# A change to a kernel

A Trainium2 kernel in raw Bass. Each change is traced through the code before it is run; then its result is given, and at the end why.

## The inputs

The reference program's inputs, by name, type and shape:

~~~text
x: float32 [6250, 256]
src: int32 [100000]
dst: int32 [100000]
L0_gnn_W: float32 [512, 256]
L0_gnn_b: float32 [256]
L0_mix_t: float32 [4]
L0_mix_w_qkv: float32 [256, 384]
L0_mix_mem_kv: float32 [2, 4, 32, 4]
L0_mix_w_out: float32 [128, 256]
L0_mix_b_out: float32 [256]
L0_mix_g_out: float32 [256]
L0_mix_g_pre: float32 [256]
L0_ffn_Wr: float32 [256, 8]
L0_ffn_br: float32 [8]
L0_ffn_ln_g: float32 [8, 256]
L0_ffn_ln_b: float32 [8, 256]
L0_ffn_W1: float32 [8, 256, 1024]
L0_ffn_b1: float32 [8, 1024]
L0_ffn_W2: float32 [8, 1024, 256]
L0_ffn_b2: float32 [8, 256]
~~~

## The kernel

This version passes the check below. Parts that the changes do not touch are left out, as marked.

~~~python
from contextlib import ExitStack
import concourse.bass as bass
from concourse import mybir
F32 = mybir.dt.float32
BF16 = mybir.dt.bfloat16
F32R = mybir.dt.float32r
I32 = mybir.dt.int32
U32 = mybir.dt.uint32
ALU = mybir.AluOpType
ACT = mybir.ActivationFunctionType
AX = mybir.AxisListType.X
ds = bass.ds
P = 128
N = 6250
D = 256
DC = D // P
# ... lines 17 to 24 left out
STEP_BLOCK = 8
S_GROUP = 4
# ... lines 27 to 29 left out
BLOCKS = (EFULL + 1 + (NT - 1) + STEP_BLOCK - 1) // STEP_BLOCK
# ... lines 31 to 35 left out
ACCW = D + 2
# ... lines 37 to 41 left out
EXPERTS, HIDDEN = 8, 1024
HC = HIDDEN // P
# ... lines 44 to 54 left out
class Links:
    def __init__(self, eng, sem):
        self.eng, self.sem, self.count = eng, sem, 0
    def after(self, ins):
        self.count = self.count + 1
        ins.then_inc(self.sem, 1)
        self.eng.wait_ge(self.sem, self.count)
def until(eng, sem, value):
    if isinstance(value, int) and value <= 0:
        return
    eng.wait_ge(sem, value)
# ... lines 66 to 82 left out
def build_program(nc, x, src, dst, gnn_W, gnn_b, w_qkv, mem_kv, w_out, b_out, g_out, g_pre,
                  Wr, br, ln_g, ln_b, W1, b1, W2, b2, out):
    ctx = ExitStack()
    with ctx:
# ... lines 87 to 92 left out
        def sem(name):
            return ctx.enter_context(nc.semaphore(name))
# ... lines 95 to 97 left out
        z_d = dram("z_d", (NT * P, D))
# ... lines 99 to 103 left out
        w2hi_d = dram("w2hi_d", (EXPERTS, P, HC * D))
        w2lo_d = dram("w2lo_d", (EXPERTS, P, HC * D))
        moetab_d = dram("moetab_d", (2, P), I32)
        w1s = sb("w1s", [P, EXPERTS * DC * HIDDEN])
        w2s, w2s_r = shared("w2s", [P, EXPERTS * HC * D])
        taken = {"a": 0, "b": 0, "c": 0}
        LATE = EXPERTS * HC * D // 2
        def lend(stage, n):
            at = taken[stage]
            taken[stage] += n
            if stage != "a":
                assert at + n <= EXPERTS * HC * D - LATE
                return w2s[:, LATE + at:LATE + at + n]
            if at + n <= LATE:
                return w2s[:, at:at + n]
            at = max(at, LATE)
            taken[stage] = at + n
            at += NT * KVW - LATE
            assert at + n <= EXPERTS * DC * HIDDEN
            return w1s[:, at:at + n]
        x_all = w1s[:, 0:NT * D].rearrange("p (t d) -> p t d", d=D)
        kv_all = w1s[:, 0:NT * KVW].rearrange("p (t w) -> p t w", w=KVW)
        xn_flat = lend("a", 6 * D)
        xn = [xn_flat[:, 2 * D * h:2 * D * (h + 1)].rearrange("p (t d) -> p t d", d=D) for h in range(LN_BUFS)]
        zs_flat = lend("a", 6 * D)
        zs = [zs_flat[:, 2 * D * h:2 * D * (h + 1)].rearrange("p (t d) -> p t d", d=D) for h in range(LN_BUFS)]
        ring = lend("a", 12 * D + DC * D)
        xnT = [ring[:, 2 * D * h:2 * D * (h + 1)].rearrange("p (t d) -> p t d", d=D) for h in range(LN_BUFS)]
        w_neigh = ring[:, 12 * D:12 * D + DC * D].rearrange("p (c d) -> p c d", c=DC)
        w_kv = lend("a", DC * 2 * HID).rearrange("p (c d) -> p c d", c=DC)
        headmask = lend("a", HID)
        w_outs = lend("a", D)
        mkT = lend("a", HID)[0:MEM]
        mv1 = lend("a", HID + 2)[0:MEM]
        thrL, thrF, Fr, cr, delta = (lend("a", NT) for _ in range(5))
        Lr = lend("a", NT + 1)
        firstlast = lend("a", 2 * EJ)
        ed_flat = lend("a", EJ * 2 * P)
        ed = ed_flat.bitcast(I32).rearrange("p (j k e) -> p j k e", j=EJ, k=2)
        steps_flat = lend("a", STEPS_J * 2 * P)
        steps_e = steps_flat.bitcast(I32).rearrange("p (j k e) -> p j k e", j=STEPS_J, k=2)
        steps_f = ed_flat.rearrange("p (j k e) -> p j k e", j=STEPS_J, k=2)
        ek = zs_flat[:, 0:8 * HID].rearrange("p (t d) -> p t d", t=8)
        kmax, kmaxb, kmaxrow, ctxs, ctxT = (xn_flat[:, k * HID:(k + 1) * HID] for k in range(5))
        xr = xn_flat[:, 3 * D:4 * D]
        acc, acc_r = shared("acc", [P, NT + 1, PAYW])
        acc_flat = acc[:, :, :].rearrange("p t w -> p (t w)")
        edge_tabs, edge_tabs_r = shared("edge_tabs", [P, 2 * P * STEPS_J])
        srcT, dstT = edge_tabs[:, 0:P * STEPS_J].bitcast(I32), edge_tabs[:, P * STEPS_J:2 * P * STEPS_J]
        G = sb("G", [P, STEP_BLOCK, ACCW])
# ... lines 154 to 160 stand in the diff
        BUCKETS = NT + 1
        ones_f, before_f, hot, seen, base, ranks, cum = (S_flat[:, k * P:k * P + n] for k, n in enumerate(
            (P, P, BUCKETS, BUCKETS, BUCKETS, BUCKETS, BUCKETS)))
        sort1 = S_flat[:, 7 * P:8 * P]
        edge, at_i = sort1[:, 0:2].bitcast(I32), sort1[:, 2:4].bitcast(I32)
        tile_i, tile_f, pos_f, row_i, row_f, bad_f = (sort1[:, 4 + k:5 + k] for k in range(6))
        tile_i, row_i = tile_i.bitcast(I32), row_i.bitcast(I32)
        bad, bad_b, flag = sort1[:, 16:19], sort1[:, 20:22].bitcast(BF16), sort1[:, 24:25].bitcast(I32)
        next_first = sort1[:, 26:27].bitcast(I32)
        QW = HC * D // SPLITS
        w2raw, w2hi, w2lo = (w2s[:, k * QW:(k + 1) * QW] for k in range(3))
        w2_parts = W2.rearrange("e (q c p) n -> e q p c n", q=SPLITS, p=P)
        ident = sb("ident", [P, P])
        iota = sb("iota", [P, P])
        before = sb("before", [P, P], BF16)
        ones_b = sb("ones_b", [P, P], BF16)
        xTs = sb("xTs", [P, D])
        mean_var = sb("mean_var", [P, NT, 2])
        r16 = sb("r16", [P, NT])
        rdeg = sb("rdeg", [P, NT])
        brows = sb("brows", [P, D], BF16)
        b1T = sb("b1T", [P, EXPERTS * HC])
        small = sb("small", [P, 200])
        Wr_s = sb("Wr_s", [P, DC, EXPERTS])
        cnt = sb("cnt", [P, EXPERTS], BF16)
        used = [0]
        def tiny(n):
            used[0] += n
            assert used[0] <= 200
            return small[:, used[0] - n:used[0]]
        q_s = lend("b", HID)
        qT_s = lend("b", HID)
        o_s = lend("b", D)
        b_s = lend("b", D)
        u_s = lend("b", D)
        bacc = lend("b", HIDDEN)
        bres = lend("b", D)
        b2s = lend("b", D)
        w_qu = lend("b", DC * (HID + D)).rearrange("p (c n) -> p c n", c=DC)
        bg_bc, bo_bc, go_bc, M2, sB = (lend("b", D) for _ in range(5))
# ... lines 201 to 207 stand in the diff
            n = RT * D
            return [v[:, k * n:(k + 1) * n].rearrange("p (t w) -> p t w", w=D) for k in range(2)]
        ub_first = [w2s[:, LATE - k * FIRST * D:LATE - (k - 1) * FIRST * D].rearrange("p (t w) -> p t w", w=D) for k in (1, 2)]
        ub_low, ub_a, ub_b, ub_acc = ub(w2s[:, 0:2 * RT * D]), ub(lend("c", 2 * RT * D)), ub(lend("c", 2 * RT * D)), ub(acc_flat)
        ub_of = [ub_first, ub_low, ub_a, ub_b, ub_a, ub_b, ub_a, ub_acc, ub_low]
        xT6 = G_flat[:, 0:RT * D].rearrange("p (t w) -> p t w", w=D)
        squares = S_flat.bitcast(BF16)[:, 0:RT * D].rearrange("p (t w) -> p t w", w=D)
        moe_at = [0]
        def inacc(n, flat=acc_flat):
            moe_at[0] += n
            assert moe_at[0] <= (NT + 1) * PAYW
            return flat[:, moe_at[0] - n:moe_at[0]]
        PART = HIDDEN // MOE_PARTS
        acc_r_flat = acc_r[:, :, :].rearrange("p t w -> p (t w)")
        moetab = inacc(2 * P)[0:1, :].bitcast(I32)
        sel = inacc(EXPERTS * P // 2).bitcast(BF16).rearrange("p (e n) -> p e n", n=P)
        xe = [inacc(2 * PAYW).rearrange("p (j w) -> p j w", w=PAYW) for _ in range(2)]
        xhi, xlo = ([inacc(DC * MT, acc_r_flat) for _ in range(2)] for _ in range(2))
        w1hi, w1lo = (inacc(DC * HIDDEN, acc_r_flat).rearrange("p (k n) -> p k n", n=HIDDEN) for _ in range(2))
        w1_end = moe_at[0]
        hhi, hlo = (inacc(HC * MT, acc_r_flat) for _ in range(2))
        b1c = [inacc(HC) for _ in range(2)]
        wid = [inacc(4).rearrange("p (j k) -> p j k", k=2) for _ in range(2)]
        nid = [inacc(2).bitcast(I32) for _ in range(2)]
        raw = [G_flat[:, k * 2 * MT:(k + 1) * 2 * MT] for k in range(2)]
        ys = [G_flat[:, 4 * MT + k * 2 * D:4 * MT + (k + 1) * 2 * D].rearrange("p (j d) -> p j d", d=D) for k in range(2)]
        w2l = [S_r[:, :, :, :].rearrange("p a b n -> p (a b n)"), edge_tabs_r[:, 0:HC * D // 2]]
        pcol = tiny(1)
        pm = tiny(1)
        gpre = tiny(DC)
        svals = tiny(STEPS_J)
        eoff = tiny(EXPERTS)
        iota8 = tiny(EXPERTS)
        padpos = tiny(EXPERTS)
        padpos_i = tiny(EXPERTS).bitcast(I32)
# ... lines 243 to 278 left out
                n *= k
            k = 0 if used3[0] + n <= D else 1
            used3[k] += n
            assert used3[k] <= (D, 2 * P * STEPS_J - RT * PAYW)[k]
            v = small3[k][:, used3[k] - n:used3[k]]
            return v.rearrange("p (a b) -> p a b", b=shape[1]) if len(shape) == 2 else v
        rn, nrm, ss6, ratio, nbias, dl, e2, w1, w2 = (tiny3(RT) for _ in range(9))
        ve, sd, rsd = (tiny3(RT, 2) for _ in range(3))
        st6, lg, mx, ix = tiny3(RT, 6), tiny3(RT, 8), tiny3(RT, 8), tiny3(RT, 8)
        mv, ixf, posf = tiny3(RT, 2), tiny3(RT, 2), tiny3(RT, 2)
        posi = [tiny3(RT, 2).bitcast(I32) for _ in range(2)]
        tile_table = tiny3(2).bitcast(I32)
        padrow = G_flat[:, RT * D:RT * D + PAYW]
        small4 = sb("small4", [P, 6 * RT * EXPERTS])
        oh1, oh2, wv, wt, rk, pp = (small4[:, k * RT * EXPERTS:(k + 1) * RT * EXPERTS].rearrange("p (t e) -> p t e", e=EXPERTS)
                                    for k in range(6))
        picked = sb("picked", [P, RT, EXPERTS], BF16)
        dcnt = sb("dcnt", [P, EXPERTS])
        bank = [ctx.enter_context(nc.psum_tensor(f"bank{i}", [P, 512], F32)) for i in range(8)]
        x_bank, z_bank = bank[0:LN_BUFS], bank[LN_BUFS:2 * LN_BUFS]
        names = """consts_pool consts_dve kv_weights_in kv_weights acc_zeroed weights_in neigh_in dve_links act_links sort_links edges_written edges_in
            unsorted_mm unsorted_ready edges_kept row_in row_hot row_rank row_pos row_out bases_mm edges_in_again
            var_ready ln_sd ln_ready xn_ready xnT_mm xnT_ready z_mm z_ready z_copied
            sd_ready rstd_ready sel_ready qu_weights
            cmp_ready counts_ready ecol_ready step_rows_out drow_in steps_in stepsf_ready stepT_ready tables_ready
            s_built p_ready acc_done waits_passed
            xa_norm xaT_mm xa_ready xa_out kv_mm kv_act kv_dve kmaxT km_ready kmaxrowT kmaxrow_ready mk_exp ek_sub ek_exp ctx_mm
            ctx_ready ctxT_mm ctxT_ready M2_mm M2_ready
            xb_in sb_in s_made qu_mm qu_evac q_sub q_exp q_ready qT_mm qT_sb o_mm o_evac o_nrm bu_ready bu_out u_out
            w1_in w2raw_in w2_split w2_out bf_mm bf_evac fold_done b1_mm late_free w2_in
            y_ready nrm_ready x1_ready ve_ready sd_done scale_ready pay_x xT_mm xT_ready
            lg_mm pick_ready e2_ready rank_mm pay_ready
            mtab_cnt mtab_ready mtab_out moetab_in zrows
            pads_out xT2_mm xs_ready xe_free w1hi_ready w1_ready h_mm h_hi h_split l2_done ys_ready y_add""".split()
        s = {n: sem(n) for n in names}
# ... lines 314 to 320 stand in the diff
        def scattered_by(g):
            return 32 * sum(GROUP_LEN[g % 2:g + 1:2])
        SCATTERED = [scattered_by(GROUPS - 1 - (GROUPS - 1 - h) % 2) for h in range(2)]
        W1_FREE = [g for g in range(GROUPS) if GROUP_AT[g] * PAYW < w1_end][-1]
        def part(it, half):
            return 2 * it + half if it else 1
        x_t = x[0:(NT - 1) * P, :].rearrange("(t p) d -> p t d", p=P)
        z_t = z_d.rearrange("(t p) d -> p t d", p=P)
        bu_t = bu_d.rearrange("t p d -> p t d")
        out_t = out.rearrange("(t p) d -> p t d", p=P)
        def moe_tiles(eng, links, body):
            def two(turn):
                body(2 * turn, 0)
                body(2 * turn + 1, 1)
            body(-1, 1)
            repeat(eng, links, two, 0, MOE_TILES // 2 - 1)
            body(MOE_TILES - 2, 0)
            body(MOE_TILES - 1, 1)
        def in_range(i, ahead):
            return not isinstance(i, int) or 0 <= i + ahead < MOE_TILES
        def expert_of(eng, t):
            return eng.value_load(moetab[0:1, ds(P + t, 1)], min_val=0, max_val=EXPERTS - 1)
        def w1_part(e, q):
            return w1s[:, ds(e * (DC * HIDDEN), DC * HIDDEN)].rearrange("p (k n) -> p k n", n=HIDDEN)[:, :, q * PART:(q + 1) * PART]
        def tiles_of(n):
            return 2 * n, 1 if n == LN_UNITS - 1 else 2
        def z_taken(eng, n):
            if n >= 0:
                eng.wait_ge(s["z_copied"], n // 2 + 1)
            if n >= 1:
                eng.wait_ge(s["z_ready"], (n + 1) // 2)
        def z_stored(eng):
            for k in range(LN_BUFS):
                eng.wait_ge(z_out[k], 16 * ((LN_UNITS - 1 - k) // LN_BUFS + 1))
        def load_w2(eng, first, end, done):
            for e in range(first, end):
                eng.dma_start(w2s_r[:, e * HC * D:(e + 1) * HC * D].bitcast(F32R), w2hi_d[e]).then_inc(done, 16)
# ... lines 358 to 364 left out
        def _(sp):
            def load_x(n):
                t0, nt = tiles_of(n)
                until(sp, x_in[n % X_AHEAD], 16 * (n // X_AHEAD))
# ... lines 369 to 429 left out
                        W1[ds(e, 1)].rearrange("o (c p) n -> p (o c) n", p=P))
            def store_split(e, q, n):
                sp.wait_ge(s["w2_split"], n + 1)
                for to, frm in ((w2hi_d, w2hi), (w2lo_d, w2lo)):
                    sp.dma_start(to[ds(e, 1), :, q * QW:(q + 1) * QW].rearrange("o p n -> (o p) n"), frm).then_inc(s["w2_out"], 16)
            def io_split(t, q):
                io_b(t)
                n = t - SPLIT_AT
                e = n - q * EXPERTS
                if e > 0:
                    store_split(e - 1, q, n - 1)
                elif q > 0:
                    store_split(EXPERTS - 1, q - 1, n - 1)
                sp.dma_start(w2raw.rearrange("p (c n) -> p c n", n=D),
                             w2_parts[ds(e, 1), q].rearrange("o p c n -> p (o c) n")).then_inc(s["w2raw_in"], 16)
            io_b(0, first=True)
            sp.wait_ge(s["M2_ready"], 1)
            for t in range(1, SPLIT_AT):
                io_load(t, *w1_of(t - 1))
            for t in range(SPLIT_AT, SPLIT_END):
                io_split(t, (t - SPLIT_AT) // EXPERTS)
            io_b(SPLIT_END)
            store_split(EXPERTS - 1, SPLITS - 1, EXPERTS * SPLITS - 1)
            sp.wait_ge(s["w2_out"], 32 * EXPERTS * SPLITS)
            def load_ub(g):
                u, b = (v[:, 0:GROUP_LEN[g], :] for v in ub_of[g])
                t0, nt = GROUP_AT[g], GROUP_LEN[g]
                sp.dma_start(u, bu_t[:, t0:t0 + nt, D:2 * D]).then_inc(pair["u_in"][g % 2], 16)
                sp.dma_start(b, bu_t[:, t0:t0 + nt, 0:D]).then_inc(pair["b_in"][g % 2], 16)
            load_ub(0)
            load_ub(1)
            for t in range(SPLIT_END + 1, NT - 1):
                io_b(t)
            io_b(NT - 1, last=True)
            store_b(NT - 1)
# ... lines 465 to 475 stand in the diff
                            sp.wait_ge(pair["scattered"][k % 2], scattered_by(k))
                    load_ub(g + 2)
            sp.wait_ge(s["mtab_ready"], 1)
            sp.dma_start(moetab_d.rearrange("k p -> p k"), tile_table,
                         allow_slow_non_contiguous=True).then_inc(s["mtab_out"], 16)
            for e in range(EXPERTS):
                r = sp.value_load(padpos_i[0:1, e:e + 1], min_val=0, max_val=PADROW - MT)
                sp.dma_start(bucket_d[ds(r, MT), :].rearrange("(j p) w -> p j w", p=P),
                             padrow.rearrange("p (o w) -> p o w", o=1).to_broadcast([P, 2, PAYW])).then_inc(s["pads_out"], 16)
                if e == 2:
                    sp.wait_ge(s["mtab_out"], 16)
                    sp.dma_start(moetab[0:1, :], moetab_d.rearrange("(o k) p -> o (k p)", o=1)).then_inc(s["moetab_in"], 16)
            sp.wait_ge(s["zrows"], 16 * 3)
            sp.wait_ge(s["pads_out"], 16 * EXPERTS)
            for h in range(2):
                sp.wait_ge(pair["scattered"][h], SCATTERED[h])
            sp.wait_ge(s["moetab_in"], 16)
            def load_xe(t, h, turn):
                r = sp.value_load(moetab[0:1, ds(t, 1)], min_val=0, max_val=PADROW)
                until(sp, s["xe_free"], t - 1)
                sp.dma_start(xe[h], bucket_d[ds(r, MT), :].rearrange("(j p) w -> p j w", p=P)).then_inc(pair["xe_in"][h], 16)
            def load_xes(turn):
                for h in range(2):
                    load_xe(2 * turn + h, h, turn)
            repeat(sp, None, load_xes, 0, MOE_TILES // 2)
            sp.wait_ge(s["y_add"], 16 * 2 * MOE_TILES)
        @block.gpsimd
        def _(pool):
            def iota_f(ap, pattern, base, mult):
                return pool.iota(ap, pattern=pattern, base=base, channel_multiplier=mult, allow_small_or_imprecise_dtypes=True)
            iota_f(iota[:, :], [[1, P]], 0, 0)
            iota_f(pcol, [[0, 1]], 0, 1)
            iota_f(thrL, [[P, NT]], 0, 0)
            iota_f(thrF, [[P, NT]], P, 0)
            iota_f(svals, [[1, STEPS_J]], 0, STEPS_J)
            iota_f(eoff, [[CAP, EXPERTS]], 0, 0)
            iota_f(iota8, [[1, EXPERTS]], 0, 0)
            iota_f(padpos, [[CAP, EXPERTS]], 0, 1)
            iota_f(idcol, [[P, NT]], 0, 1).then_inc(s["consts_pool"], 1)
            def sort_places():
                pool.wait_ge(s["unsorted_ready"], 2)
                with pool.If(pool.value_load(flag[0:1, 0:1], min_val=0, max_val=1) > 0):
                    def place(row):
                        pool.wait_ge(s["row_pos"], row + 1)
                        stand_alone(pool, s["waits_passed"])
                        for k in range(2):
                            pool.indirect_dma_start(out=edges_d.rearrange("r k (e o) -> (r k e) o", o=1),
                                                    out_offset=bass.IndirectOffsetOnAxis(ap=at_i[:, k:k + 1], axis=0),
                                                    in_=edge[:, k:k + 1], in_offset=None).then_inc(s["row_out"], 16)
                    repeat(pool, None, place, 0, EROWS)
                    pool.wait_ge(s["row_out"], 32 * EROWS)
            def step_rows():
                pool.wait_ge(s["ecol_ready"], 1)
                for j in range(STEPS_J):
                    pool.indirect_dma_start(out=steps_e[:, j].rearrange("p k e -> p (k e)"), out_offset=None,
                                            in_=edges_d.rearrange("r k e -> r (k e)"),
                                            in_offset=bass.IndirectOffsetOnAxis(ap=ecol_i[:, j:j + 1], axis=0)
                                            ).then_inc(s["steps_in"], 16)
            sort_places()
            pool.wait_ge(s["edges_written"], 8 * 16)
            step_rows()
# ... lines 537 to 549 stand in the diff
                for tt in range(GROUP_LEN[g]):
                    t = GROUP_AT[g] + tt
                    n = TAIL if t == NT - 1 else P
                    for c in range(2):
                        pool.indirect_dma_start(out=bucket_d[:, :],
                                                out_offset=bass.IndirectOffsetOnAxis(ap=posi[g % 2][0:n, tt, c:c + 1], axis=0),
                                                in_=acc[0:n, t, :], in_offset=None).then_inc(pair["scattered"][g % 2], 16)
            pool.wait_ge(s["late_free"], 1)
            for j in range(2):
                pool.dma_start(bucket_d[PADROW + j * P:PADROW + (j + 1) * P, :], padrow).then_inc(s["zrows"], 16)
            pool.dma_start(out[NT * P:NT * P + P, :], padrow[:, 0:D]).then_inc(s["zrows"], 16)
            pool.wait_ge(s["w2_out"], 32 * EXPERTS * SPLITS)
            w2_after = {1: (2, 3), 2: (7,), 4: (6,), 5: (4, 5), 7: (0, 1)}
            for g in range(GROUPS):
                scatters(g)
                for e in w2_after.get(g, ()):
                    load_w2(pool, e, e + 1, s["w2_in"])
            def load_w2l(t, g):
                e = expert_of(pool, t)
                if not isinstance(t, int) or t > 0:
                    pool.wait_ge(s["l2_done"], MOE_PARTS * t + 2 * g - 2)
                    stand_alone(pool, s["waits_passed"])
                n = HC * D // 2
                pool.dma_start(w2l[g].bitcast(F32R), w2lo_d[ds(e, 1), :, g * n:(g + 1) * n].rearrange("o p n -> (o p) n")
                               ).then_inc(pair["w2l_in"][g], 16)
            def add_y(t, par, j):
                pool.wait_ge(s["ys_ready"], t + 1)
                until(pool, s["y_add"], 16 * (2 * t + j))
                stand_alone(pool, s["waits_passed"])
                pool.indirect_dma_start(out=out[:, :], out_offset=bass.IndirectOffsetOnAxis(ap=nid[par][:, j:j + 1], axis=0),
                                        in_=ys[par][:, j, :], in_offset=None, compute_op=ALU.add).then_inc(s["y_add"], 16)
            for h in range(2):
                pool.wait_ge(pair["scattered"][h], SCATTERED[h])
            pool.wait_ge(s["moetab_in"], 16)
            def moe(i, par):
                for g in range(2):
# ... lines 586 to 593 left out
        def _(act):
# ... lines 595 to 613 left out
            def unit_xn(n):
                t0, nt = tiles_of(n)
                act.wait_ge(s["ln_ready"], n + 1)
                until(act, s["xnT_mm"], n + 1 - LN_BUFS)
# ... lines 618 to 620 left out
            def unit_xnT(n):
# ... lines 622 to 624 left out
                until(act, s["z_mm"], n + 1 - LN_BUFS)
                act.activation(xnT[h][:, 0:nt, :], x_bank[h][:, 0:nt * D].rearrange("p (t d) -> p t d", d=D),
                               ACT.Copy).then_inc(s["xnT_ready"], 1)
            def unit_z(n):
# ... lines 629 to 631 left out
                until(act, z_out[h], 16 * (n // LN_BUFS))
# ... lines 633 to 655 left out
            with act.If(act.value_load(flag[0:1, 0:1], min_val=0, max_val=1) > 0):
# ... lines 657 to 659 left out
                def feed(row):
                    until(act, s["row_out"], 32 * row)
# ... lines 662 to 682 left out
            def late_weights():
                for to, frm in ((w_qu[:, :, HID:HID + D], gnn_W[0:D, :].rearrange("(c p) n -> p c n", p=P)),
# ... lines 685 to 692 left out
                                (bacc[0:EXPERTS, :], b1[:, :]),
# ... lines 694 to 707 left out
            def norm_a(t):
                until(act, s["xaT_mm"], t)
                norm_x(xr, t).then_inc(s["xa_norm"], 1)
            def copy_a(t):
                act.wait_ge(s["xaT_mm"], t + 1)
                until(act, s["kv_mm"], t)
                until(act, s["xa_out"], 16 * t)
# ... lines 715 to 748 left out
            def copy_qT(t):
                act.wait_ge(s["qT_mm"], t + 1)
                until(act, s["o_mm"], t)
# ... lines 752 to 794 left out
            def r_xT(g):
                nt = GROUP_LEN[g]
                until(act, s["lg_mm"], g)
                for half in range((nt + 2) // 3):
                    act.wait_ge(s["xT_mm"], part(g, half))
                    left = min(nt - 3 * half, 3)
                    if left > 2:
                        act.activation(xT6[:, 3 * half + 2, :], bank[2 * half + 1][:, 0:D], ACT.Copy)
                    n = min(left, 2)
                    act.activation(xT6[:, 3 * half:3 * half + n, :], bank[2 * half][:, 0:n * D].rearrange("p (t d) -> p t d", d=D),
# ... lines 805 to 825 left out
            def moe(i, par):
# ... lines 827 to 830 left out
                for q in range(MOE_PARTS):
                    n = MOE_PARTS * (i + 1) + q
                    if in_range(i, 1):
                        act.wait_ge(s["h_mm"], n + 1)
                        until(act, s["h_split"], n - 1)
# ... lines 836 to 843 left out
                    if in_range(i, 1):
                        act.wait_ge(s["act_links"], gelu_done)
                        until(act, s["l2_done"], n - MOE_PARTS + 1)
# ... lines 847 to 852 left out
        def _(dve):
# ... lines 854 to 860 left out
            dve.memset(G[:, :, D:ACCW], 1.0)
# ... lines 862 to 897 left out
            def z_unit(n):
# ... lines 899 to 901 left out
                until(dve, z_out[h], 16 * (n // LN_BUFS))
# ... lines 903 to 963 left out
            def tables():
# ... lines 965 to 967 left out
                for k, thr in ((0, thrL), (1, thrF)):
                    for j in range(EJ):
                        a = dve.tensor_scalar(cmpb[0:EP, k * EJ + j, 0:NT], thr[0:EP], fl[0:EP, k, j:j + 1], None, ALU.is_gt)
# ... lines 971 to 985 left out
                dve.tensor_scalar(ecol_i, ecol, float(EROWS - 1), None, ALU.min)
                dve.tensor_scalar(d128, dcol, float(P), None, ALU.mult).then_inc(s["ecol_ready"], 1)
            for n in range(-2, LN_UNITS + 2):
                if n + 2 < LN_UNITS:
                    stats(n + 2)
                if 0 <= n + 1 < LN_UNITS:
                    scales(n + 1)
                if n >= 2 and n % 2:
                    z_unit(n - 2)
                if n == LN_SORT - 3:
                    sort_check()
                if n == LN_SORT - 1:
                    step_tables()
                if n == LN_SORT + 1:
                    step_counts()
                if n == LN_STEPS:
                    dve.wait_ge(s["steps_in"], 16 * STEPS_J)
                    dve.wait_ge(s["ecol_ready"], 1)
                    dve.tensor_copy(steps_f[:, :, 0, :], steps_e[:, :, 0, :])
                    for j in range(STEPS_J):
                        a = dve.tensor_scalar(steps_f[:, j, 1, :], steps_e[:, j, 1, :], d128[:, j:j + 1], None, ALU.subtract)
                    a.then_inc(s["stepsf_ready"], 1)
                if n in (LN_STEPS + 1, LN_STEPS + 2):
                    k = n - LN_STEPS - 1
                    to = (srcT, dstT)[k][:, :].rearrange("e (p j) -> e j p", j=STEPS_J)
                    dve.wait_ge(s["stepT_ready"], k + 1)
                    for b, j0, j1 in ((6, 0, 4), (7, 4, STEPS_J)):
                        a = dve.tensor_copy(to[:, j0:j1, :], bank[b][:, 0:(j1 - j0) * P].rearrange("e (j p) -> e j p", p=P))
                    a.then_inc(s["tables_ready"], 1)
            L.after(dve.tensor_tensor(rstd1, mean_var[:, :, 1], rstd, ALU.mult))
            L.after(dve.tensor_tensor(rstd1, rstd1, rstd, ALU.mult))
            dve.tensor_scalar(rstd1, rstd1, float(D), None, ALU.mult).then_inc(s["rstd_ready"], 1)
            dve.wait_ge(s["sd_ready"], 1)
            L.after(dve.tensor_scalar(r16[:, :], r16[:, :], TINY, None, ALU.max))
            L.after(dve.reciprocal(r16[:, :], r16[:, :]))
# ... lines 1021 to 1027 stand in the diff
            def build_S(group, half, slot):
                dve.tensor_tensor(S_half[half][:, slot, :, :], iota[:, :].rearrange("p (o n) -> p o n", o=1).to_broadcast([P, S_GROUP, P]),
                                  dstT[:, ds(S_GROUP * group, S_GROUP)].rearrange("p (g o) -> p g o", o=1).to_broadcast([P, S_GROUP, P]),
                                  ALU.is_equal).then_inc(s["s_built"], 1)
            def walk(i, half, hooks={}):
                _, places = nc.values_load_multi_w_load_instructions(
                    acc_at[0:1, ds(STEP_BLOCK * i, STEP_BLOCK)], engines=[mybir.EngineType.DVE], min_val=0, max_val=NT * PAYW,
                    skip_runtime_bounds_check_because="a count of at most NT tiles, times the width of one")
                for k in range(STEP_BLOCK):
                    step = STEP_BLOCK * i + k
                    if k % S_GROUP == 0:
                        until(dve, s["p_ready"], step - S_GROUP)
                        build_S(2 * i + k // S_GROUP + 2, 1 - half, k // S_GROUP)
                    dve.wait_ge(s["p_ready"], step + 1)
                    until(dve, s["acc_done"], step)
                    to = acc_flat[:, ds(places[k], ACCW)]
                    dve.tensor_tensor(to, to, bank[k % 4][:, 0:ACCW], ALU.add).then_inc(s["acc_done"], 1)
                    if k in hooks:
                        hooks[k]()
            build_S(0, 0, 0)
            build_S(1, 0, 1)
            def late_weights():
                dve.wait_ge(s["weights_in"], 16 * (N_WEIGHTS - DC - 1))
                for c in range(DC):
                    a = dve.tensor_scalar(w_qu[:, c, 0:HID], w_qu[:, c, 0:HID], gpre[:, c:c + 1], None, ALU.mult)
                a.then_inc(s["qu_weights"], 1)
            def out_weights():
                dve.tensor_scalar(go_bc[:, :], go_bc[:, :], float(D) ** 0.5, None, ALU.mult)
                L.after(dve.tensor_copy(bres[0:EXPERTS, :], b2s[0:EXPERTS, :]))
            def bias_rows(k):
                to = brows[32 * k:32 * k + EXPERTS, :]
                L.after(dve.tensor_copy(brows[0:EXPERTS, :] if k == 0 else bsplit[0:EXPERTS, :], bres[0:EXPERTS, :]))
                part_k = brows[0:EXPERTS, :] if k == 0 else bsplit[0:EXPERTS, :]
                if k:
                    dve.tensor_copy(to, part_k)
                if k < 2:
# ... lines 1064 to 1066 left out
            def kmax_tile(t, rows=P):
                dve.wait_ge(s["kv_act"], t + 1)
                until(dve, s["kv_dve"], t)
# ... lines 1070 to 1078 left out
            blocks(lambda i, h, turn: walk(i, h, a_hooks(i)), 0, NT - 1)
# ... lines 1080 to 1089 left out
            def sub_k(g, nt=8, rows=P):
                until(dve, s["ctx_mm"], g + 0)
# ... lines 1092 to 1096 left out
            blocks(lambda i, h, turn: walk(i, h, {0: lambda: sub_k(i - A2)}), A2, A2 + 6)
# ... lines 1098 to 1109 left out
            def b_q1(t):
# ... lines 1111 to 1114 left out
                until(dve, s["u_out"], 16 * t)
# ... lines 1116 to 1124 left out
            def b_o2(t):
                dve.wait_ge(s["o_nrm"], t + 1)
                dve.wait_ge(s["s_made"], t + 1)
                until(dve, s["bu_out"], 16 * t)
# ... lines 1129 to 1139 left out
            def b_fold(e, n):
                dve.wait_ge(s["bf_mm"], 2 * e + n + 1)
                c = bacc[0:EXPERTS, n * 512:(n + 1) * 512]
                dve.scalar_tensor_tensor(out=c, in0=bank[5][0:EXPERTS, :], scalar=ident[0:EXPERTS, ds(e, 1)],
                                         in1=c, op0=ALU.mult, op1=ALU.add).then_inc(s["bf_evac"], 1)
            def with_split(hooks):
                def more(t):
                    n = t - SPLIT_AT - 1
                    def split_w2():
                        dve.wait_ge(s["w2raw_in"], 16 * (n + 1))
                        until(dve, s["w2_out"], 32 * n)
# ... lines 1151 to 1153 left out
            def fold_hooks(t):
                hk = b_hooks(t)
                e = t - 16
                hk[4] = lambda: (until(dve, s["bf_evac"], 2 * e), b_fold(e, 0))
# ... lines 1158 to 1160 left out
            for first, end, hooks in ((1, SPLIT_AT + 1, b_hooks), (SPLIT_AT + 1, 16, with_split(b_hooks)), (16, 24, with_split(fold_hooks)),
                                      (24, SPLIT_END + 1, with_split(b_hooks)), (SPLIT_END + 1, NT, b_hooks)):
                blocks(lambda i, h, turn: walk(i, h, hooks(i - B0)), B0 + first, B0 + end)
                if end == 24:
                    dve.wait_ge(s["b1_mm"], 1)
                    dve.tensor_copy(b1T[:, :].rearrange("p (e c) -> p c e", c=HC),
                                    bank[5][:, 0:HC * EXPERTS].rearrange("p (c e) -> p c e", e=EXPERTS))
            walk(B0 + NT, (B0 + NT) % 2, {1: lambda: b_o1(NT - 1), 6: lambda: b_o2(NT - 1)})
            blocks(lambda i, h, turn: walk(i, h), B0 + NT + 1, BLOCKS)
            dve.wait_ge(s["acc_done"], STEP_BLOCK * BLOCKS)
# ... lines 1171 to 1306 left out
            def turned(t, par, e):
                dve.wait_ge(s["xT2_mm"], t + 1)
                until(dve, s["h_mm"], MOE_PARTS * (t - 1))
                L.after(dve.tensor_copy(xhi[par].bitcast(F32R), bank[4][:, :]))
                dve.tensor_copy(b1c[par], b1T[:, ds(e * HC, HC)])
# ... lines 1312 to 1315 left out
            def weigh(t, par):
                dve.wait_ge(s["l2_done"], MOE_PARTS * (t + 1))
                dve.wait_ge(s["xe_free"], t + 1)
                until(dve, s["y_add"], 32 * (t - 1))
# ... lines 1320 to 1350 left out
        def _(pe):
            pe.wait_ge(s["consts_dve"], 2)
            def turn_unit(n):
# ... lines 1354 to 1356 left out
                until(pe, s["xnT_ready"], n + 1 - LN_BUFS)
# ... lines 1358 to 1371 left out
            def turn_steps(k):
                pe.wait_ge(s["stepsf_ready"], 1)
                until(pe, s["tables_ready"], k)
# ... lines 1375 to 1378 left out
                if n < LN_UNITS:
                    turn_unit(n)
                if n == 1:
                    pe.wait_ge(s["neigh_in"], 16)
                if n >= 1:
                    z_unit(n - 1)
            for n in range(LN_SORT - 1):
                ln_step(n)
            pe.wait_ge(s["unsorted_ready"], 1)
            pe.matmul(bank[6][:, 0:1], ones_b[:, :], bad_b[:, 0:1], start=True, stop=True).then_inc(s["unsorted_mm"], 1)
            ln_step(LN_SORT - 1)
            pe.wait_ge(s["unsorted_ready"], 2)
            with pe.If(pe.value_load(flag[0:1, 0:1], min_val=0, max_val=1) > 0):
                pe.wait_ge(s["bases_mm"], 1)
                pe.matmul(bank[6][:, 0:BUCKETS], ones_f, hot, start=True, stop=True).then_inc(s["bases_mm"], 1)
                def rank_row(row):
                    pe.wait_ge(s["row_hot"], row + 1)
                    pe.matmul(bank[6][:, 0:BUCKETS], before_f, hot, start=True, stop=False)
                    pe.matmul(bank[6][:, 0:BUCKETS], ones_f, seen, start=False, stop=True).then_inc(s["row_rank"], 1)
                repeat(pe, None, rank_row, 0, EROWS)
            pe.wait_ge(s["cmp_ready"], 1)
            for k in range(2):
                for j in range(EJ):
                    m = pe.matmul(bank[6 + k][:, 0:NT], ones_b[0:EP, :], cmpb[0:EP, k * EJ + j, 0:NT], start=(j == 0), stop=(j == EJ - 1))
                m.then_inc(s["counts_ready"], 1)
            for n in range(LN_SORT, LN_UNITS + 1):
                ln_step(n)
                if n in (LN_STEPS, LN_STEPS + 1):
                    turn_steps(n - LN_STEPS)
            z_taken(pe, LN_UNITS - 1)
            pe.wait_ge(s["tables_ready"], 2)
            def follow(spare=7):
                pe.matmul(bank[spare][:, 0:P], before[:, :], ones_b[:, :], start=True, stop=True)
            def walk(i, half, turn, hooks={}):
                if -1 in hooks:
                    hooks[-1]()
# ... lines 1415 to 1424 stand in the diff
                        hooks[k]()
                        if k in (3, 7):
                            follow()
            def turn_a(t):
                pe.wait_ge(s["xa_norm"], t + 1)
                until(pe, s["xa_ready"], t)
                for c in range(DC):
                    m = pe.transpose(bank[5][:, c * P:(c + 1) * P], xr[:, c * P:(c + 1) * P], ident[:, :])
                m.then_inc(s["xaT_mm"], 1)
            def kv(t):
                pe.wait_ge(s["xa_ready"], t + 1)
                until(pe, s["kv_act"], t)
                for c in range(DC):
                    m = pe.matmul(bank[4][:, 0:2 * HID], xTs[:, c * P:(c + 1) * P], w_kv[:, c, :], start=(c == 0), stop=(c == DC - 1))
                m.then_inc(s["kv_mm"], 1)
            pe.wait_ge(s["consts_dve"], 3)
            pe.wait_ge(s["kv_weights"], 1)
            turn_a(0)
            blocks(lambda i, h, turn: walk(i, h, turn, {2: lambda: turn_a(i + 1), 6: lambda: kv(i)}), 0, NT - 1)
            kv(NT - 1)
            pe.wait_ge(s["kv_dve"], NT)
            pe.transpose(bank[6][:, 0:P], kmax, ident[:, :]).then_inc(s["kmaxT"], 1)
            follow()
            pe.wait_ge(s["km_ready"], 1)
            pe.transpose(bank[6][:, 0:P], kmaxb, ident[:, :]).then_inc(s["kmaxrowT"], 1)
            follow()
            pe.wait_ge(s["mk_exp"], 1)
            pe.matmul(bank[5][:, 0:HID + 2], mkT[:, :], mv1[:, :], start=True, stop=False, skip_group_check=True)
            def ctx_mm(g, nt=8, rows=P, last=False):
                pe.wait_ge(s["ek_exp"], g + 1)
                if g == 0:
                    pe.wait_ge(s["kv_act"], NT)
                for j in range(nt):
                    m = pe.matmul(bank[5][:, 0:HID + 2], ek[0:rows, j, :],
                                  kv_all[0:rows, ds(8 * g + j, 1), HID:KVW].rearrange("p o w -> p (o w)"),
                                  start=False, stop=last, skip_group_check=True)
                m.then_inc(s["ctx_mm"], 1)
            A2 = NT - 1
            blocks(lambda i, h, turn: walk(i, h, turn, {7: lambda: ctx_mm(i - A2)}), A2, A2 + 6)
# ... lines 1464 to 1473 left out
            def qu(t):
                pe.wait_ge(s["xb_in"], 16 * (t + 1))
                until(pe, s["qu_evac"], t)
# ... lines 1477 to 1482 left out
            def mix_out(t):
                pe.wait_ge(s["qT_sb"], t + 1)
                until(pe, s["o_evac"], t)
                pe.matmul(bank[6][:, P:P + D], qT_s, M2[:, :], start=True, stop=True).then_inc(s["o_mm"], 1)
            def bfold(e, n):
                until(pe, s["bf_evac"], 2 * e + n)
# ... lines 1489 to 1501 left out
            blocks(lambda i, h, turn: walk(i, h, turn, b_hooks(i - B0)), B0, B0 + 16)
            pe.wait_ge(s["w1_in"], 16 * EXPERTS)
            blocks(lambda i, h, turn: walk(i, h, turn, fold_hooks(i - B0)), B0 + 16, B0 + 24)
            pe.wait_ge(s["bf_evac"], 2 * EXPERTS)
            for c in range(HC):
                m = pe.matmul(bank[5][:, c * EXPERTS:(c + 1) * EXPERTS], bacc[0:EXPERTS, c * P:(c + 1) * P], ident[0:EXPERTS, 0:EXPERTS],
# ... lines 1508 to 1510 left out
            blocks(lambda i, h, turn: walk(i, h, turn, b_hooks(i - B0)), B0 + 24, B0 + NT)
            walk(B0 + NT, (B0 + NT) % 2, (B0 + NT) // 2)
            blocks(lambda i, h, turn: walk(i, h, turn), B0 + NT + 1, BLOCKS)
            pe.wait_ge(s["acc_done"], STEP_BLOCK * BLOCKS)
            def r_turn(g):
                t0, nt = GROUP_AT[g], GROUP_LEN[g]
                for half in range((nt + 2) // 3):
                    pe.wait_ge(s["pay_x"], part(g, half))
                    for tt in range(3 * half, min(3 * half + 3, nt)):
                        at = (tt - 3 * half) % 2 * D
                        for c in range(DC):
                            m = pe.transpose(bank[2 * half + (tt - 3 * half) // 2][:, at + c * P:at + (c + 1) * P],
# ... lines 1523 to 1525 left out
            def r_logits(g):
                nt = GROUP_LEN[g]
                for half in range((nt + 2) // 3):
                    pe.wait_ge(s["xT_ready"], part(g, half))
                    for tt in range(3 * half, min(3 * half + 3, nt)):
# ... lines 1531 to 1555 left out
            def turn_x(t, par, turn):
                pe.wait_ge(pair["xe_in"][par], 16 * (turn + 1))
                until(pe, s["xs_ready"], t)
# ... lines 1559 to 1562 left out
            def layer1(t, par, q):
# ... lines 1564 to 1567 left out
                until(pe, s["h_hi"], n - MOE_PARTS + 1)
                for half in range(2):
                    c = 2 * q + half
                    to = bank[q][:, half * MT:(half + 1) * MT]
# ... lines 1572 to 1578 left out
            def layer2(t, par, q, e):
                n = MOE_PARTS * t + q
                to = [bank[6 + par][:, j * D:(j + 1) * D] for j in range(2)]
                if q == 0:
                    until(pe, s["ys_ready"], t - 1)
# ... lines 1584 to 1589 left out
                for c in (2 * q, 2 * q + 1):
                    w_hi = w2s_r[:, ds(e * (HC * D) + c * D, D)].bitcast(F32R)
                    at = c % (HC // 2) * D
                    w_lo = w2l[q // 2][:, at:at + D].bitcast(F32R)
                    for j in range(2):
# ... lines 1595 to 1597 left out
                        m = pe.matmul(to[j], lo, w_hi, start=False, stop=(c == HC - 1), skip_group_check=True)
# ... lines 1599 to 1614 left out
            def two(turn):
                turns[0] = turn
                moe(2 * turn, 0)
                moe(2 * turn + 1, 1)
# ... lines 1619 to 1631 left out
def kernel(**inputs):
    import numpy as _np
    import concourse.bacc as _bacc
# ... lines 1635 to 1646 left out
~~~

## The check

Each version is built for the chip and then run in the instruction-level simulator with its race detector on. The run must end, and the outputs must be finite and agree with the reference within bounds. A version can fail by a data race, a semaphore race, a deadlock, NaN or inf, wrong values, a read of memory that it has not written, or a refusal by the build. The simulator fills memory that was never written with NaN and refuses most reads of bytes that still belong to an earlier tile.

## Change 1, to the kernel above

~~~diff
--- before.py
+++ after.py
@@ -154,7 +154,9 @@
         S, S_r = shared("S", [P, 2, S_GROUP, P])
         S_flat = S[:, :, :, :].rearrange("p a b n -> p (a b n)")
         GW = STEP_BLOCK * ACCW
-        G_half = [G, ring[:, 0:GW].rearrange("p (k w) -> p k w", w=ACCW)]
+        G_part = [v.rearrange("p (k w) -> p k w", w=ACCW) for v in (G[:, :, :].rearrange("p k w -> p (k w)"), ring[:, 0:GW],
+                                                                   w2s[:, EXPERTS * HC * D - GW:EXPERTS * HC * D])]
+        PARTS = len(G_part)
         S_half = [S, ring[:, GW:GW + 2 * S_GROUP * P].rearrange("p (a b n) -> p a b n", a=2, b=S_GROUP)]
         G_flat = G[:, :, :].rearrange("p k w -> p (k w)")
         junk = S_flat
@@ -201,7 +203,7 @@
         drow_flat = lend("b", P * STEPS_J)[0:1, :]
         acc_at = drow_flat.bitcast(I32)
         epad = drow_flat[:, 0:2 * D].bitcast(I32)
-        cmpb = lend("b", 14 * 32).bitcast(BF16).rearrange("p (j d) -> p j d", j=14)
+        cmpb = bacc[:, 0:14 * 32].bitcast(BF16).rearrange("p (j d) -> p j d", j=14)
         sqj = lend("b", D)
         bsplit = lend("b", D // 2).bitcast(BF16)
         def ub(v):
@@ -314,7 +316,7 @@
         pair = {n: [sem(f"{n}{h}") for h in range(2)] for n in (
             "u_in", "b_in", "x1_out", "scattered",
             "xe_in", "w2l_in")}
-        g_in = [[sem(f"g_in{h}{k}") for k in range(STEP_BLOCK // S_GROUP)] for h in range(2)]
+        g_in = [[sem(f"g_in{h}{k}") for k in range(STEP_BLOCK // S_GROUP)] for h in range(PARTS)]
         x_in = [sem(f"x_in{k}") for k in range(X_AHEAD)]
         UN = 8
         z_out = [sem(f"z_out{k}") for k in range(LN_BUFS)]
@@ -465,11 +467,12 @@
             sp.wait_ge(s["u_out"], 16 * NT)
             sp.wait_ge(s["bu_out"], 16 * NT)
             load_ub(2)
-            load_ub(3)
             for g in range(GROUPS):
                 t0, nt = GROUP_AT[g], GROUP_LEN[g]
                 sp.wait_ge(s["x1_ready"], g + 1)
                 sp.dma_start(out_t[:, t0:t0 + nt, :], acc[:, t0:t0 + nt, 0:D]).then_inc(pair["x1_out"][g % 2], 16)
+                if g == 0:
+                    load_ub(3)
                 if 2 <= g <= GROUPS - 3:
                     if ub_of[g + 2] is ub_acc:
                         for k in (1, 2):
@@ -537,13 +540,13 @@
             pool.wait_ge(s["tables_ready"], 2)
             z_stored(pool)
             for step in range(STEP_BLOCK * BLOCKS):
-                half, k = step // STEP_BLOCK % 2, step % STEP_BLOCK
+                h, k = step // STEP_BLOCK % PARTS, step % STEP_BLOCK
                 if k % S_GROUP == 0:
-                    until(pool, s["p_ready"], step - 2 * STEP_BLOCK + S_GROUP)
+                    until(pool, s["p_ready"], step - PARTS * STEP_BLOCK + S_GROUP)
                     stand_alone(pool, s["waits_passed"])
-                pool.indirect_dma_start(out=G_half[half][:, k, 0:D], out_offset=None, in_=z_d[:, :],
+                pool.indirect_dma_start(out=G_part[h][:, k, 0:D], out_offset=None, in_=z_d[:, :],
                                         in_offset=bass.IndirectOffsetOnAxis(ap=srcT[:, step:step + 1], axis=0)
-                                        ).then_inc(g_in[half][k // S_GROUP], 16)
+                                        ).then_inc(g_in[h][k // S_GROUP], 16)
             def scatters(g):
                 pool.wait_ge(s["pay_ready"], g + 1)
                 stand_alone(pool, s["waits_passed"])
@@ -1021,7 +1024,8 @@
             dve.tensor_scalar(rstd1, rstd, 1.0, None, ALU.add)
             dve.tensor_scalar(r16[:, :], r16[:, :], float(D) ** 0.5, None, ALU.mult).then_inc(s["rstd_ready"], 1)
             dve.wait_ge(s["tables_ready"], 2)
-            dve.memset(G_half[1][:, :, D:ACCW], 1.0)
+            for v in G_part[1:]:
+                dve.memset(v[:, :, D:ACCW], 1.0)
             dve.memset(kmax, -3e38).then_inc(s["consts_dve"], 1)
             dve.wait_ge(s["drow_in"], 16)
             L.after(dve.tensor_scalar(acc_at, drow_flat, float(PAYW), None, ALU.mult))
@@ -1415,10 +1419,10 @@
                 for k in range(STEP_BLOCK):
                     step = STEP_BLOCK * i + k
                     if k % S_GROUP == 0:
-                        pe.wait_ge(g_in[half][k // S_GROUP], 16 * S_GROUP * (turn + 1))
+                        pe.wait_ge(g_in[i % PARTS][k // S_GROUP], 16 * S_GROUP * (i // PARTS + 1))
                         pe.wait_ge(s["s_built"], 2 * i + k // S_GROUP + 1)
                     until(pe, s["acc_done"], step - 3)
-                    pe.matmul(bank[k % 4][:, 0:ACCW], S_half[half][:, k // S_GROUP, k % S_GROUP, :], G_half[half][:, k, :], start=True, stop=True).then_inc(s["p_ready"], 1)
+                    pe.matmul(bank[k % 4][:, 0:ACCW], S_half[half][:, k // S_GROUP, k % S_GROUP, :], G_part[i % PARTS][:, k, :], start=True, stop=True).then_inc(s["p_ready"], 1)
                     if k in (3, 5, 7):
                         follow()
                     if k in hooks:
~~~

### Trace

1. Hunks in order.
 - Buffers: `G_half` becomes `G_part`, three views: `G`, `ring[:, 0:GW]`, and the last `GW` words of `w2s`. `PARTS = 3`.
 - `cmpb` leaves its own `lend("b", 448)` and aliases `bacc[:, 0:448]`.
 - `g_in` grows from 2x2 to 3x2 semaphores.
 - sp: `load_ub(3)` moves from before the group loop to after the `x1_ready >= 1` wait and the x1 store of group 0.
 - pool: part index is `step // 8 % 3`, and the reuse wait is `p_ready >= step - 24 + 4`.
 - dve: the ones columns of parts 1 and 2 are set before `consts_dve`.
 - pe: the wait is `g_in[i % 3][k // 4] >= 64 * (i // 3 + 1)`, and the operand comes from `G_part[i % 3]`.

2. Sizes. `ACCW = 258`, so `GW = 8*258 = 2064`. `w2s` has 8*8*256 = 16384 words and `LATE = 8192`. Part 2 is words 14320..16383, or offset 6128..8191 above `LATE`. No new memory is allocated.

3. Does stage "b" reach offset 6128? `HID` is 128 (`kmax` is transposed to `0:P`). `cmpb` had 14 rows, so `EJ = 7`. STEPS_J is 7 if the roughly 830 steps follow from the printed `B0 + NT + 1 <= BLOCKS` layout. Offsets:
 - q_s, qT_s: 256; o_s, b_s, u_s: 1024
 - bacc: 2048; bres, b2s: 2560
 - w_qu 2*(128+256): 3328; five D: 4608
 - drow 7*128: 5504; sqj: 5760; bsplit 128: 5888.
 The end is 5888 <= 6128. With the old `cmpb` it would have been 6336, which would overlap, so the alias is what makes room. Stage "a" uses `w2s` only below `LATE`.

4. Does stage "c" reach it? `ub_a` and `ub_b` are each 2*RT*D. With two halves of up to three tiles in `r_turn`, RT is 6, so each is 3072 and `ub_b` ends at offset 6144. That crosses into part 2 by 16 words (row k=0, columns 0..15). `ub_of[3]` is `ub_b`, so `load_ub(3)` must come after the last gathers and matmuls of part 2. In the new place it follows `sp.wait_ge(s["x1_ready"], 1)`. The group phase on dve follows `dve.wait_ge(s["acc_done"], STEP_BLOCK * BLOCKS)`. Each `acc_done` follows its own `p_ready`, which is the completion of the matmul that read the part, and that matmul waited for its gathers. The overlap is closed by this chain, provided group 0's x1 is made in that phase, as the layout shows.

5. Can the moved load starve anyone? Group 0 needs load 0 and group 1 needs load 1, both issued earlier. Load 4 is already issued only after `x1_ready >= 3`, two groups ahead. Load 3 after `x1_ready >= 1` is earlier relative to its use than that, so no cycle arises. `u_in[1]` and `b_in[1]` see load 1 then load 3 in the same order, further apart than before.

6. Other writers of words 14320..16383. `load_w2` for expert 7 writes 14336..16383 and expert 6 writes 12288..14335. Both come from pool after `scatters(2)` and `scatters(4)`, hence after `pay_ready`, which is past the whole walk. `w2raw`, `w2hi` and `w2lo` sit at the bottom of `w2s`. `ub_first` lies just under `LATE`. `ub_low` starts at 0. None meets part 2 during the walk.

7. Pool run by hand. Steps 0..23 fill parts 0, 1 and 2; the threshold is step - 20 <= 0, so there is no wait. The steps of part 1 also had no positive threshold before (step 8 gave -4, step 12 gave 0), and `z_stored` precedes them. Steps 16..23 lose thresholds 4 and 8, but now write fresh memory instead of `G`. Step 24 rewrites part 0 slots 0..3 and waits `p_ready >= 4`, so steps 0..3 have been read. Step 28 waits 8 and covers slots 4..7. A middle trip: step 400 is block 50, part 2, k=0; its previous tenant is block 47, steps 376..379, and the wait is 380. Last block 103 is part 1 at step 824: wait 804, previous tenant block 100, steps 800..803. All are exact.

8. PE waits. Block 0: `g_in[0][0] >= 64`, met by four gathers of 16. Block 3: `g_in[0][0] >= 128`. Can the gathers of block 3 help meet block 0's wait? They are issued only after `p_ready >= 4`, when PE has passed that wait. Block 103: `g_in[1][.] >= 64*35`; part 1 was filled at blocks 1, 4, ..., 103, which is 35 times. Counts agree. PE at block i needs pool at block i, and pool needs p_ready at least 20 steps back, so no deadlock.

9. Uninitialised columns. Gathers write 0:D only. Columns D:ACCW of part 2 are set by `for v in G_part[1:]`, and the following `memset(kmax...)` signals `consts_dve`; PE waits `consts_dve >= 3` before its walk. The bytes are disjoint from the concurrent gathers. The Vector engine's queue is strict FIFO as the Trainium skill's page "TensorE: Matmul & The Clock Gate" states, so the increment of the later memset covers the earlier ones.

10. `cmpb` over `bacc`. dve writes `cmpb` in the counts stage, and PE reads it after `cmp_ready`. Then act's `late_weights` loads `b1` into `bacc[0:EXPERTS, :]`. Are these ordered? PE issues the count matmuls before `ln_step(LN_SORT)`, and act follows `xnT_mm` and `z_mm` of later units; MATMULs complete in program order. A load issued after act's last units is therefore behind the reads. The call site is in left-out lines; the definition stands after the sort section. `b_fold` reads `bacc` much later. Nothing printed shows a collision.

11. Is `i % PARTS` usable as a list index? It needs `i` to be a Python integer. The definition of `blocks` is left out. `ctx_mm` tests `if g == 0` on `i - A2` to emit a wait, and pool runs the same span with plain `range`. That favours integers, although `until` and `ds` also admit runtime values. Shapes and dtypes of the new operand match the old: fp32 in SBUF, [128, 258], 258 <= 512 columns.

12. `S_half` stays at two halves with unchanged `s_built` and `p_ready` waits. Any `G_half` use in left-out lines cannot be seen; the three printed uses were all converted. Two more semaphores are taken.

13. Weighing. The riskiest new access is part 2 under `ub_b`'s last 16 words, ordered with `load_ub(3)` standing behind `sp.wait_ge(s["x1_ready"], g + 1)`. The next is `cmpb` in `bacc`, dependent on an unseen call site. Then comes the integer nature of `i`. No failure follows from the printed lines, so the version is expected to pass.

Verdict before the run: it passes the check (chance of passing: 73 in 100).

### Result

The version passed the check. It also gave the right result on a Trainium2 chip.

## Why change 1 passed

A near version failed with a data race:

~~~text
RaceCondition: Single-core race (core 0)
WRITE(w2s_lent) without proper synchronization with prior op READ(w2s_lent) which is DVE instruction #589, but this WRITE is only synchronized with DVE instructions through #580. The current op is SDMA packets on SWDGE queue 0 (qPoolDynamic) engines 0,1,2,3,4,5,6,7,8,9,10,11,12,13,14,15 (#263 on engine 0).
Prior Instruction I-9649 : DVE TensorTensor out=[dt.float32@w2s_lent_set+10240:[[16384, 8], [1, 256]]] in=[dt.float32@w2s_lent_set+10240:[[16384, 8], [1, 256]], dt.bfloat16@w2s_lent_set+28800:[[32768, 8], [1, 256]]] op=AluOpType.subtract  update:S[dve_links]++1
[cut]
~~~

From that version to this one:

~~~diff
--- before.py
+++ after.py
@@ -204,5 +204,5 @@
         acc_at = drow_flat.bitcast(I32)
         epad = drow_flat[:, 0:2 * D].bitcast(I32)
-        cmpb = lend("b", 14 * 32).bitcast(BF16).rearrange("p (j d) -> p j d", j=14)
+        cmpb = bacc[:, 0:14 * 32].bitcast(BF16).rearrange("p (j d) -> p j d", j=14)
         sqj = lend("b", D)
         bsplit = lend("b", D // 2).bitcast(BF16)
~~~

The tightest place is the top of `w2s`. The third part takes words 14320..16383, that is 6128 and up above `LATE`, while every `lend("b", ...)` buffer grows upward from `LATE`. With `cmpb = bacc[:, 0:14 * 32]` the last of them, `bsplit`, ends at 5888, or word 14080, which leaves 240 words free.

The near version lends `cmpb` its own 448 words. Then `bsplit` covers 6208..6335, or words 14400..14527, inside the third part. The message agrees. The bf16 operand at `w2s_lent_set+28800` starts at word 14400 (`bsplit`), and +10240 is offset 2048 (`bres`), so the reader is very likely the subtraction in `bias_rows`. The SWDGE writer is, likely, a `z_d` gather into `G_part[2]`. A gather waits at most for `p_ready` at its step minus 20, and for nothing positive at steps 16..23, and for the gather in the message that does not reach the `bias_rows` read. The message does not name the step; it orders the write with DVE only through #580, before the read #589.

The deciding rule comes from the code and the message: against another engine's earlier accesses, a gather into a lent region needs either disjoint bytes or a wait or barrier that covers those accesses, directly or through other engines. The alias supplies the first. `cmpb` itself is used for the counts before `bacc` is loaded with `b1`; the simulator reported no race there. The chip result was right too; the near version on a chip is not run.

The trace in hindsight. Step 3 decided it: stage "b" ends at 5888 against a limit of 6128, and at 6336 with the old `cmpb`. Recounting gives the same totals, and the message's operands fit them: `bres` at offset 2048 gives the assumed `HID` of 128, and word 14400, which is 8192 + 6208, then gives `STEPS_J` of 7.

Step 4's `RT` of 6 and step 8's last block 103 were guesses from unprinted constants. Steps 10 and 11 rested on left-out lines (the call of act's `late_weights`, and `blocks`); the pass settles those doubts for the checker. Step 9 draws completion of the earlier memsets from queue order.

To carry over. When a new DMA buffer is carved from the top of a region that a bump allocator also fills, sum that allocator's final offset and compare it with the buffer's first word. Where they overlap, look for a wait between each DMA write and the other buffer's accesses to those bytes, whichever comes first.
